# A change to a kernel

A Trainium2 kernel in raw Bass. Each change is traced through the code before it is run; then its result is given, and at the end why.

## The inputs

From the reference program:

~~~python
kernel_name = 'mk_flamingo_gated_d1_seqx_r8_09de60'
~~~

The reference program's inputs, by name, type and shape:

~~~text
x: float32 [8, 256, 256]
ctx_2048: float32 [8, 64, 256]
itok_Sx4_0_63: int32 [256, 4]
g_xattn: float32 [1]
g_ffn: float32 [1]
L0_xattn_desc_router: float32 [64, 256]
L0_xattn_W_q: float32 [256, 256]
L0_xattn_b_q: float32 [256]
L0_ffn_gate_W_packed: int32 [2048, 128]
L0_ffn_gate_scales: float32 [2048, 8]
L0_ffn_up_W_packed: int32 [2048, 128]
L0_ffn_up_scales: float32 [2048, 8]
L0_ffn_down_W_packed: int32 [256, 1024]
L0_ffn_down_scales: float32 [256, 64]
~~~

## The kernel

This version passes the check below. Parts that the changes do not touch are left out, as marked.

~~~python
from contextlib import ExitStack
import concourse.bass as bass
from concourse import mybir
ALU = mybir.AluOpType
ACT = mybir.ActivationFunctionType
AXIS = mybir.AxisListType
F32 = mybir.dt.float32
F32R = mybir.dt.float32r
BF16 = mybir.dt.bfloat16
I32 = mybir.dt.int32
U32 = mybir.dt.uint32
U8 = mybir.dt.uint8
F8E5 = mybir.dt.float8e5
P = 128
LN_EPS = 1e-5
MASKED = -3.0e38
GELU_CUBIC = 0.044715
GELU_SCALE = 0.7978845608028654
MAGNITUDES = 0x0E0E0E0E
SIGNS = 0x80808080 - (1 << 32)
FP4_SHIFT = 16384.0
def build_program(
# ... lines 23 to 38 left out
):
    BATCH, SEQ, D = x.shape
    SETS = ctx_sets.shape[1]
    PICKS = token_sets.shape[1]
    MLP = gate_packed.shape[0]
    KT = D // P
    HALVES = SEQ // P
    CB = 2
    CHUNKS = BATCH // CB
    ST = SEQ
    TOK = CB * ST
    UNITS = MLP // P
    STEPS = CHUNKS * UNITS
    PAIRS = UNITS // 2
    SECTIONS = ((0, 1), (1, 2), (2, 4), (4, 6), (6, 8))
    BLK = 32
    SEGS = 6
    CODES = SEGS * P
    NB = 2 * P // BLK
    GU = 4 * P
    RING = 2
    BANKS = 4
    LAG = 2
    SCORE_SCALE = float(D) ** -0.5
    assert KT == 2 and HALVES == 2 and UNITS == 16 and P == HALVES * SETS and down_packed.shape[0] == D
    (TURN, STATS_1, SCORE, PICK, WEIGH, ATTEND, ADD, CENTER, SPLIT_HI, SPLIT_LO) = range(10)
    FIRST_STEPS = ((1, 1, 2, 3, 5, 6, 7, 8, 9, 10), (8, 9, 9, 10, 11, 12, 13, 14, 15, 15))
    LATER_STEPS = ((0, 0, 1, 2, 3, 4, 5, 7, 8, 8), (6, 6, 7, 8, 9, 10, 11, 13, 14, 14))
    def at_out(c):
        return (8, 11) if c == CHUNKS - 1 else (12, 15)
    BY_BLOCKS = CB
    SQ = 32
    GROUPS = P // SQ
    x_v = x.rearrange("b (p h) d -> p b (h d)", h=HALVES)
    out_v = out.rearrange("b (p h) d -> p b (h d)", h=HALVES)
    ctx_v = ctx_sets.rearrange("b n d -> n b d")
    packed_rows = [w.rearrange("(r p v) j -> p r (v j)", p=P, v=2) for w in (gate_packed, up_packed)]
    packed_down = down_packed.rearrange("(a h) (r j) -> h a r j", a=KT, j=P)
    scale_rows = [s.rearrange("(r p v) b -> p r (v b)", p=P, v=2) for s in (gate_scales, up_scales)]
    scale_down = down_scales.rearrange("(a h) b -> h a b", a=KT)
    with ExitStack() as stack:
        def sb(name, shape, dt=F32):
            return stack.enter_context(nc.sbuf_tensor(name, shape, dt))
        def psum(name, shape):
            return stack.enter_context(nc.psum_tensor(name, shape, F32))
        def sem(name):
            return stack.enter_context(nc.semaphore(name))
        x_sb = sb("x_sb", [P, BATCH, HALVES * D])
        ctx_sb = sb("ctx_sb", [P, BATCH, D])
        tok_sb = sb("tok_sb", [P, HALVES, PICKS], I32)
        router_sb = sb("router_sb", [SETS, D])
# ... lines 90 to 99 left out
        half_gate = sb("half_gate", [P, 2])
        ident = sb("ident", [P, P])
        minus_half = sb("minus_half", [P, HALVES])
        stats_1 = sb("stats_1", [P, CB, HALVES, 6])
# ... lines 104 to 110 left out
        shift_2 = sb("shift_2", [P, CB, HALVES])
        x_t = sb("x_t", [P, CB, KT, ST])
        normed = sb("normed", [P, CB, HALVES, D])
        scores = sb("scores", [P, CB, HALVES, SETS])
# ... lines 115 to 119 left out
        probs = sb("probs", [P, CB, HALVES, SETS])
        probs_t = sb("probs_t", [P, CB, ST])
        out_t = sb("out_t", [P, KT, TOK])
        packed = sb("packed", [P, 2, 2, CODES], I32)
        scales_sb = sb("scales_sb", [P, PAIRS, SEGS, NB])
        down_scales_sb = sb("down_scales_sb", [P, KT, PAIRS, NB])
        code_bytes = sb("code_bytes", [P, 2, 2, CODES // 4], I32)
        magnitudes = sb("magnitudes", [P, 2 * CODES // 4], I32)
        code_bits = sb("code_bits", [P, 2, 2 * CODES // 4], I32)
        w_nat = sb("w_nat", [P, 2, 2 * CODES])
        w_hi = sb("w_hi", [P, UNITS, CODES], F32R)
        w_lo = sb("w_lo", [P, UNITS, CODES], F32R)
        xt_hi = sb("xt_hi", [P, 2, KT, TOK], F32R)
        xt_lo = sb("xt_lo", [P, 2, KT, TOK], F32R)
        act = sb("act", [P, RING, TOK])
        hits = act[:, 0, :].rearrange("p (k h n) -> p k h n", k=PICKS, h=HALVES)
        warm_src = act[:, 1, 0:P].bitcast(BF16)
        bq_wide = act[:, 1, P:P + KT * P].rearrange("p (k e) -> p k e", k=KT)
        wq_sb = out_t[:, 0, :].rearrange("p (k d) -> p k d", k=KT)
        act_hi = sb("act_hi", [P, RING, TOK], F32R)
        act_lo = sb("act_lo", [P, RING, TOK], F32R)
        ring_ps = psum("ring_ps", [P, BANKS, TOK])
        acc_ps = psum("acc_ps", [P, KT, TOK])
        att_ps = psum("att_ps", [P, CB, TOK])
        x_loaded = [sem(f"x_loaded{b}") for b in range(CB)]
        x_next_loaded = sem("x_next_loaded")
# ... lines 146 to 176 left out
        tile_turned = sem("tile_turned")
# ... lines 178 to 195 left out
        shift_2_ready = sem("shift_2_ready")
        var_2_ready = sem("var_2_ready")
        rstd_2_ready = sem("rstd_2_ready")
        normed_ready = sem("normed_ready")
        ln2_turned = sem("ln2_turned")
        xt_hi_ready = sem("xt_hi_ready")
        xt_lo_ready = sem("xt_lo_ready")
        gate_done = sem("gate_done")
        up_done = sem("up_done")
        cubic_done = sem("cubic_done")
        tanh_done = sem("tanh_done")
        squared = sem("squared")
        gated = sem("gated")
        inter_done = sem("inter_done")
        inter_hi = sem("inter_hi")
        inter_lo = sem("inter_lo")
        down_done = sem("down_done")
        acc_copied = sem("acc_copied")
        out_turned = sem("out_turned")
        out_ready = sem("out_ready")
        last_down = sem("last_down")
        last_lo = sem("last_lo")
        def next_sequences(c, n, stage):
            steps = FIRST_STEPS if c == 0 else LATER_STEPS
            return [(c + 1) * CB + i for i in range(CB) if c + 1 < CHUNKS and n == steps[i][stage]]
        def tile_of(u):
            return 3 * (u // 2) + u % 2
        def down_tile_of(u):
            return 3 * (u // 2) + 2
        def tiles_after_gate(n):
            return [tile_of(n + 2)] if n > 1 and n + 2 < UNITS else []
        def tiles_after_up(n):
            return [down_tile_of(2)] if n == 2 else []
        def tiles_after_down(n):
            return [down_tile_of(n + 2)] if n % 2 == 1 and n > 1 and n + 2 < UNITS else []
        BANK, BEFORE, holder = {}, {}, {}
        def place(what, bank):
            BANK[what], BEFORE[what] = bank, holder.get(bank)
            holder[bank] = what
# ... lines 235 to 255 left out
        def bank_of(kind, i):
            if kind == "tile" and i in (3, 4):
                return acc_ps[:, i - 3, :]
            return ring_ps[:, BANK[kind, i], :]
        def normed_bank(b):
            return acc_ps[:, b, :] if b < CB else att_ps[:, b % CB, :]
        block = stack.enter_context(nc.Block())
        @block.sync
        def _(sp):
            def load_x(b0, b1, done):
                sp.dma_start(x_sb[:, b0:b1, :], x_v[:, b0:b1, :]).then_inc(done, 16)
            def load_rows(i, m, queue):
                r0, r1 = SECTIONS[i]
                queue.dma_start(packed[:, r0 // 2 % 2, r0 % 2:r0 % 2 + r1 - r0, m * 2 * P:(m + 1) * 2 * P],
                                packed_rows[m][:, r0:r1, :]).then_inc(packed_loaded[i], 16)
            def load_down(i):
                r0, r1 = SECTIONS[i]
                for a in range(KT):
                    at = (4 + a) * P
                    sp.dma_start(packed[:, r0 // 2 % 2, r0 % 2:r0 % 2 + r1 - r0, at:at + P],
                                 packed_down[:, a, r0:r1, :]).then_inc(packed_loaded[i], 16)
            def load_blocks(b):
                if b == BY_BLOCKS:
                    sp.wait_ge(scores_done, b - 1)
                else:
                    sp.wait_ge(x_t_copied, b)
                for k in range(KT):
                    for g in range(GROUPS):
                        at = k * P + g * SQ
                        sp.dma_start(x_t[g * SQ:(g + 1) * SQ, 0, k, :].rearrange("p (t c) -> p t c", c=SQ),
                                     x[b, :, at:at + SQ].rearrange("(t p) c -> p t c", p=SQ)).then_inc(blocks_loaded, 16)
            def load_ctx(b0, b1, done):
                for h in range(HALVES):
                    sp.dma_start(ctx_sb[h * SETS:(h + 1) * SETS, b0:b1, :], ctx_v[:, b0:b1, :]).then_inc(done, 16)
            load_x(0, 1, x_loaded[0])
            sp.dma_start(bq_sb[:, :], b_q.rearrange("(k p) -> p k", p=P),
                         allow_slow_non_contiguous=True).then_inc(small_loaded, 16)
            load_rows(0, 0, sp)
            load_down(0)
            load_x(1, 2, x_loaded[1])
            sp.dma_start(down_scales_sb[:, :, :, :].rearrange("p a r b -> p a (r b)"),
                         scale_down).then_inc(down_scales_loaded, 16)
            load_ctx(0, CB, ctx_loaded)
            for i in (1, 2):
                for m in range(2):
                    load_rows(i, m, sp)
                load_down(i)
            load_x(CB, 2 * CB, x_next_loaded)
            load_ctx(CB, BATCH, ctx_rest_loaded)
            load_blocks(BY_BLOCKS)
            for i in (3, 4):
                sp.wait_ge(compacted, 2 * (i - 2))
                for m in range(2):
                    load_rows(i, m, sp)
                load_down(i)
            load_x(2 * CB, BATCH, x_rest_loaded)
            def store(b):
                sp.wait_ge(out_ready, b + 1)
                sp.dma_start(out_v[:, b, :], x_sb[:, b, :]).then_inc(stored, 16)
            for b in range(BY_BLOCKS + 1, BATCH - 1):
                load_blocks(b)
            for b in range(CB):
                store(b)
            load_blocks(BATCH - 1)
            for b in range(CB, BATCH):
                store(b)
            sp.wait_ge(stored, 16 * BATCH)
        @block.gpsimd
        def _(pool):
            pool.dma_start(tok_sb[:, :, :], token_sets.rearrange("(p h) k -> p h k", h=HALVES)).then_inc(tokens_loaded, 16)
            pool.memset(warm_src[:, :], 0.0).then_inc(warm_made, 1)
            pool.memset(ident[:, :], 0.0).then_inc(ident_made, 1)
            pool.iota(iota_i[:, :], [[1, SETS]], base=0, channel_multiplier=0).then_inc(iota_made, 1)
            pool.wait_ge(ident_made, 1)
            pool.affine_select(out=ident[:, :], in_=ident[:, :], compare_op=ALU.not_equal, fill=1.0, base=0,
                               pattern=[[-1, P]], channel_multiplier=1).then_inc(ident_made, 1)
            pool.memset(minus_half[:, :], -0.5).then_inc(minus_half_made, 1)
# ... lines 333 to 335 left out
            def root_1(b):
                pool.wait_ge(var_1_ready, b + 1)
                if b == 0:
                    pool.wait_ge(minus_half_made, 1)
                if b >= CB:
                    pool.wait_ge(scores_read, b - CB + 1)
                pool.tensor_tensor(rstd_1[:, b % CB, :], var_1[:, b % CB, :], minus_half[:, :],
                                   ALU.pow).then_inc(rstd_1_ready, 1)
            def root_2(b):
                pool.wait_ge(var_2_ready, b + 1)
                if b >= CB:
                    pool.wait_ge(normed_ready, HALVES * (b - CB + 1))
                pool.tensor_tensor(rstd_2[:, b % CB, :], var_2[:, b % CB, :], minus_half[:, :],
                                   ALU.pow).then_inc(rstd_2_ready, 1)
            def scale_rows_of(r, i):
                if r == 0 and i == 0:
                    pool.wait_ge(scales_loaded, 16 * 2)
                if i == 0:
                    pool.wait_ge(unpacked, r + 1)
                    if r >= 2:
                        pool.wait_ge(tile_turned, 3 * (r - 1))
                codes = code_bits[:, r % 2, :].bitcast(F8E5)[:, i * CODES:i * CODES + GU].rearrange(
                    "p (b k) -> p b k", k=BLK // 2)
                s = (scales_sb[:, r, 0:4, :].rearrange("p g b -> p (g b)").unsqueeze(2)
                     .to_broadcast([P, 4 * NB, BLK // 2]))
                pool.tensor_tensor(w_nat[:, r % 2, i * GU:(i + 1) * GU].rearrange("p (b k) -> p b k", k=BLK // 2),
                                   codes, s, ALU.mult).then_inc(scaled, 1)
            def scale_down_of(r):
                if r == 0:
                    pool.wait_ge(down_scales_placed, 1)
                codes = code_bits[:, r % 2, :].bitcast(F8E5).rearrange("p (i w) -> p i w", i=2)[:, :, GU:CODES].rearrange(
                    "p i (b k) -> p i b k", k=BLK // 2)
                s = (scales_sb[:, r, 4:6, :].rearrange("p a b -> p (a b)").unsqueeze(1).unsqueeze(3)
                     .to_broadcast([P, 2, 2 * NB, BLK // 2]))
                pool.tensor_tensor(w_nat[:, r % 2, 2 * GU:3 * GU].rearrange("p (i b k) -> p i b k", i=2, k=BLK // 2),
                                   codes, s, ALU.mult).then_inc(scaled, 1)
            def low_part(s):
                pool.wait_ge(inter_hi, s + 1)
                if s >= RING:
                    pool.wait_ge(down_done, s - RING + 1)
                pool.tensor_tensor(act_lo[:, s % RING, :], act[:, s % RING, :],
                                   act_hi[:, s % RING, :].bitcast(F32), ALU.subtract).then_inc(inter_lo, 1)
            pool.wait_ge(small_loaded, 16)
            pool.tensor_copy(bq_wide[:, :, :], bq_sb[:, :].unsqueeze(2).to_broadcast([P, KT, P])).then_inc(bq_spread, 1)
            pool.wait_ge(mask_made, 1)
            pool.tensor_tensor(hits[:, 0:2], hits[:, 0:2], hits[:, 2:4], ALU.add).then_inc(mask_made, 1)
            pool.wait_ge(mask_made, 2)
            pool.tensor_tensor(allowed[:, :, :], hits[:, 0], hits[:, 1], ALU.add).then_inc(mask_made, 1)
            root_1(0)
            root_1(1)
            scale_rows_of(0, 0)
            scale_rows_of(0, 1)
            root_2(0)
            scale_down_of(0)
            for i in range(2):
# ... lines 391 to 393 left out
            for i in range(2):
                scale_rows_of(2, i)
            for c in range(CHUNKS):
                for n in range(UNITS):
                    s = c * UNITS + n
                    if c == 0 and n % 2 == 1 and n > 1 and (n + 3) // 2 < PAIRS:
                        for i in range(2):
                            scale_rows_of((n + 3) // 2, i)
                    if s >= 1:
                        low_part(s - 1)
                    for b in next_sequences(c, n, STATS_1):
                        root_1(b)
                    for b in next_sequences(c, n, ADD):
                        root_2(b)
                    if c == 0 and n % 2 == 0 and 2 <= n and n // 2 + 1 < PAIRS:
                        scale_down_of(n // 2 + 1)
        @block.scalar
        def _(sc):
            sc.dma_start(wq_sb[:, :, :], w_q.rearrange("(k p) d -> p k d", p=P)).then_inc(wq_loaded, 16)
            sc.dma_start(router_sb[:, :], router).then_inc(router_loaded, 16)
            sc.dma_start(packed[:, 0, 0:1, 2 * P:4 * P], packed_rows[1][:, 0:1, :]).then_inc(packed_loaded[0], 16)
            for m in range(2):
                sc.dma_start(scales_sb[:, :, 2 * m:2 * m + 2, :],
                             scale_rows[m].rearrange("p r (v b) -> p r v b", v=2)).then_inc(scales_loaded, 16)
            def compact(r):
                for i, (r0, _) in enumerate(SECTIONS):
                    if r == r0:
                        sc.wait_ge(packed_loaded[i], 16 * 4)
                if r >= 2:
                    sc.wait_ge(unpacked, r - 1)
                sc.activation(code_bytes[:, r % 2, 1, :].bitcast(U8),
                              packed[:, r // 2 % 2, r % 2, :].bitcast(U8).rearrange("p (j b) -> p j b", b=4)[:, :, 0],
                              ACT.Copy).then_inc(compacted, 1)
            def rows_high(u):
                sc.wait_ge(tile_turned, tile_of(u) + 1)
                sc.activation(w_hi[:, u, 0:GU], bank_of("tile", tile_of(u)), ACT.Copy,
                              scale=FP4_SHIFT).then_inc(rows_hi, 1)
            def down_tile_high(r):
                k = 3 * r + 2
                sc.wait_ge(tile_turned, k + 1)
                tile = bank_of("tile", k)
                sc.activation(w_hi[:, 2 * r:2 * r + 2, GU:CODES], tile.rearrange("p (v w) -> p v w", v=2),
                              ACT.Copy, scale=FP4_SHIFT).then_inc(down_hi, 1)
            def tile_high(k):
                r, t = divmod(k, 3)
                if t < 2:
                    rows_high(2 * r + t)
                else:
                    down_tile_high(r)
            def x_t_out(b):
                sc.wait_ge(x_turned, b + 1)
                sc.activation(x_t[:, b % CB, :, :], att_ps[:, b % CB, :].rearrange("p (k t) -> p k t", k=KT), ACT.Copy).then_inc(x_t_copied, 1)
            def lead_out(b):
                sc.wait_ge(lead_ready, b + 1)
                for k, factor in enumerate((-0.5, 0.5)):
                    i = sc.activation(lead_tanh[:, b % CB, :, k], lead[:, b % CB, :], ACT.Tanh, scale=factor)
                i.then_inc(lead_tanh_ready, 1)
            def probs_out(b):
                sc.wait_ge(probs_turned, b + 1)
                if b == 0:
                    sc.wait_ge(gates_ready, 2)
                if b < CB:
                    sc.activation(probs_t[0:SETS, b, :], acc_ps[0:SETS, b, ST:2 * ST], ACT.Copy,
                                  scale=half_gate[0:SETS, 0:1]).then_inc(probs_copied, 1)
                else:
                    sc.activation(probs_t[:, b % CB, 0:P], att_ps[:, b % CB, 0:P], ACT.Copy,
                                  scale=half_gate[:, 0:1]).then_inc(probs_copied, 1)
            def x_out(b):
                sc.wait_ge(normed_ready, HALVES * (b + 1))
                sc.activation(x_sb[:, b, :], att_ps[:, b % CB, :], ACT.Copy).then_inc(x_copied, 1)
            def normalise(b):
                q = b % CB
                sc.wait_ge(shift_2_ready, b - CB + 1)
                sc.wait_ge(ln2_turned, b - CB + 1)
                for h in range(HALVES):
                    sc.activation(normed[:, q, h, :].rearrange("p (i j) -> p i j", i=2),
                                  x_sb[:, b, h * D:(h + 1) * D].rearrange("p (j i) -> p i j", i=2), ACT.Identity,
                                  bias=shift_2[:, q, h:h + 1], scale=rstd_2[:, q, h:h + 1]).then_inc(normed_ready, 1)
            def ln2_high(b):
                sc.wait_ge(ln2_turned, b + 1)
                at = b % CB * ST
                sc.activation(xt_hi[:, b // CB % 2, :, at:at + ST], normed_bank(b).rearrange("p (k t) -> p k t", k=KT),
                              ACT.Copy).then_inc(xt_hi_ready, 1)
            def acc_out(c, slices):
                sc.wait_ge(down_done, UNITS * (c + 1))
                if c > 0:
                    sc.wait_ge(out_turned, CB * c)
                for a in slices:
                    sc.activation(out_t[:, a, :], acc_ps[:, a, :], ACT.Copy, scale=half_gate[:, 1:2]).then_inc(acc_copied, 1)
            def square(s):
                sc.wait_ge(gate_done, s + 1)
                if s >= RING:
                    sc.wait_ge(inter_lo, s - RING + 1)
                sc.activation(act[:, s % RING, :], bank_of("gate", s), ACT.Square).then_inc(squared, 1)
            def tanh(s):
                sc.wait_ge(cubic_done, s + 1)
                sc.activation(act[:, s % RING, :], act[:, s % RING, :], ACT.Tanh,
                              scale=GELU_SCALE * GELU_CUBIC).then_inc(tanh_done, 1)
            def high_part(s):
                sc.wait_ge(inter_done, s + 1)
                if s >= RING:
                    sc.wait_ge(down_done, s - RING + 1)
                sc.activation(act_hi[:, s % RING, :], act[:, s % RING, :], ACT.Copy).then_inc(inter_hi, 1)
# ... lines 497 to 570 left out
        def _(dve):
            reached = {}
            def mark(done, ins):
                assert done not in reached
                reached[done] = len(reached) + 1
                ins.then_inc(attn, 1)
            def after(done):
                dve.wait_ge(attn, reached[done])
            def half(b, h):
                return x_sb[:, b, h * D:(h + 1) * D]
            def turn_blocks(b):
                dve.wait_ge(blocks_loaded, 16 * KT * GROUPS * (b - BY_BLOCKS + 1))
                dve.wait_ge(scores_done, b)
                dve.transpose(x_t[:, 1, :, :].rearrange("p k t -> p (k t)"),
                              x_t[:, 0, :, :].rearrange("p k t -> p (k t)")).then_inc(x_t_copied, 1)
            def input_stats(b):
                if b < CB:
                    dve.wait_ge(x_loaded[b], 16)
                elif b == CB:
                    dve.wait_ge(x_next_loaded, 16)
                elif b == 2 * CB:
                    dve.wait_ge(x_rest_loaded, 16)
                for h in range(HALVES):
                    mark(("stats", b, h), dve.bn_stats(stats_1[:, b % CB, h, :], half(b, h)))
            def input_variance(b):
                for h in range(HALVES):
                    after(("stats", b, h))
                    mark(("moments", b, h), dve.bn_aggr(moments_1[:, b % CB, h, :], stats_1[:, b % CB, h, :]))
                after(("moments", b, HALVES - 1))
                dve.tensor_scalar(var_1[:, b % CB, :], moments_1[:, b % CB, :, 1], LN_EPS, None,
                                  ALU.add).then_inc(var_1_ready, 1)
            def read_scores(b):
                q = b % CB
                dve.wait_ge(scores_done, b + 1)
                dve.wait_ge(rstd_1_ready, b + 1)
                for h in range(HALVES):
                    i = dve.scalar_tensor_tensor(scores[:, q, h, :], att_ps[:, q, h * SETS:(h + 1) * SETS],
                                                 rstd_1[:, q, h:h + 1], score_bias[:, h, :], ALU.mult, ALU.add)
                i.then_inc(scores_read, 1)
            def find_top(b):
                q = b % CB
                dve.wait_ge(scores_read, b + 1)
                for h in range(HALVES):
                    i = dve.max(top8[:, q, h, :], scores[:, q, h, :])
                mark(("top8", b), i)
            def find_lead(b):
                q = b % CB
                after(("top8", b))
                dve.tensor_tensor(lead[:, q, :], top8[:, q, :, 1], top8[:, q, :, 0], ALU.subtract).then_inc(lead_ready, 1)
            def find_where(b):
                q = b % CB
                for h in range(HALVES):
                    i = dve.max_index(top8_at[:, q, h, :], top8[:, q, h, :], scores[:, q, h, :])
                mark(("top8_at", b), i)
                after(("top8_at", b))
                mark(("picked", b), dve.tensor_tensor(
                    picked[:, q], iota_i[:, :].unsqueeze(1).unsqueeze(1).to_broadcast([P, HALVES, 2, SETS]),
                    top8_at[:, q, :, 0:2].unsqueeze(3).to_broadcast([P, HALVES, 2, SETS]), ALU.is_equal))
            def weigh(b):
                q = b % CB
                dve.wait_ge(lead_tanh_ready, b + 1)
                after(("picked", b))
                mark(("weighed", b), dve.scalar_tensor_tensor(
                    picked[:, q], lead_tanh[:, q].unsqueeze(3).to_broadcast([P, HALVES, 2, SETS]), 1.0, picked[:, q],
                    ALU.add, ALU.mult))
                after(("weighed", b))
                dve.tensor_tensor(probs[:, q, :, :], picked[:, q, :, 0], picked[:, q, :, 1], ALU.add).then_inc(probs_ready, 1)
            def add_attention(b):
                dve.wait_ge(attended, b + 1)
                x_now = x_sb[:, b, :].rearrange("p (h d) -> p h d", h=HALVES)
                mark(("x_updated", b), dve.tensor_tensor(x_now, att_ps[:, :, 0:D], x_now, ALU.add))
            def update_stats(b):
                q = b % CB
                if b < CB:
                    dve.wait_ge(attended, b + 1)
                else:
                    after(("x_updated", b))
                for h in range(HALVES):
                    x_now = att_ps[:, q, h * D:(h + 1) * D] if b < CB else half(b, h)
                    mark(("stats_2", b, h), dve.bn_stats(stats_2[:, q, h, :], x_now))
            def update_variance(b):
                q = b % CB
                for h in range(HALVES):
                    after(("stats_2", b, h))
                    mark(("moments_2", b, h), dve.bn_aggr(moments_2[:, q, h, :], stats_2[:, q, h, :]))
                after(("moments_2", b, HALVES - 1))
                dve.tensor_scalar(var_2[:, q, :], moments_2[:, q, :, 1], LN_EPS, None, ALU.add).then_inc(var_2_ready, 1)
            def normalise(b):
                q = b % CB
                dve.wait_ge(rstd_2_ready, b + 1)
                for h in range(HALVES):
                    dve.tensor_scalar(normed[:, q, h, :].rearrange("p (i j) -> p i j", i=2),
                                      att_ps[:, q, h * D:(h + 1) * D].rearrange("p (j i) -> p i j", i=2),
                                      moments_2[:, q, h, 0:1], rstd_2[:, q, h:h + 1],
                                      ALU.subtract, ALU.mult).then_inc(normed_ready, 1)
            def find_shift(b):
                q = b % CB
                dve.wait_ge(rstd_2_ready, b + 1)
                dve.scalar_tensor_tensor(shift_2[:, q, :], moments_2[:, q, :, 0], -1.0, rstd_2[:, q, :],
                                         ALU.mult, ALU.mult).then_inc(shift_2_ready, 1)
            def ln2_low(b):
                dve.wait_ge(xt_hi_ready, b + 1)
                at = b % CB * ST
                dve.tensor_tensor(xt_lo[:, b // CB % 2, :, at:at + ST],
                                  normed_bank(b).rearrange("p (k t) -> p k t", k=KT),
                                  xt_hi[:, b // CB % 2, :, at:at + ST].bitcast(F32), ALU.subtract).then_inc(xt_lo_ready, 1)
            def add_output(b):
                dve.wait_ge(out_turned, b + 1)
                dve.tensor_tensor(x_sb[:, b, :], att_ps[:, b % CB, :], x_sb[:, b, :], ALU.add).then_inc(out_ready, 1)
            def unpack(r, stage):
                both = code_bytes[:, r % 2, :, :].rearrange("p i w -> p (i w)")
                if stage == 0:
                    dve.wait_ge(compacted, r + 1)
                    dve.tensor_scalar(code_bytes[:, r % 2, 0, :], code_bytes[:, r % 2, 1, :], 4, None,
                                      ALU.logical_shift_left).then_inc(lined_up, 1)
                elif stage == 1:
                    dve.wait_ge(lined_up, 2 * r + 1)
                    if r > 0:
                        dve.wait_ge(unpacked, r)
                    dve.tensor_scalar(magnitudes[:, :], both, 3, MAGNITUDES, ALU.logical_shift_right,
                                      ALU.bitwise_and).then_inc(lined_up, 1)
                else:
                    dve.wait_ge(lined_up, 2 * r + 2)
                    if r >= 2:
                        dve.wait_ge(scaled, 3 * (r - 1))
                    dve.scalar_tensor_tensor(code_bits[:, r % 2, :], both, SIGNS, magnitudes[:, :], ALU.bitwise_and,
                                             ALU.bitwise_or).then_inc(unpacked, 1)
            def rows_low(u):
                dve.wait_ge(rows_hi, u + 1)
                dve.scalar_tensor_tensor(w_lo[:, u, 0:GU], bank_of("tile", tile_of(u)), FP4_SHIFT,
                                         w_hi[:, u, 0:GU].bitcast(F32), ALU.mult, ALU.subtract).then_inc(rows_lo, 1)
            def down_tile_low(r):
                dve.wait_ge(down_hi, r + 1)
                dve.scalar_tensor_tensor(w_lo[:, 2 * r:2 * r + 2, GU:CODES],
                                         bank_of("tile", 3 * r + 2).rearrange("p (v w) -> p v w", v=2), FP4_SHIFT,
                                         w_hi[:, 2 * r:2 * r + 2, GU:CODES].bitcast(F32), ALU.mult,
                                         ALU.subtract).then_inc(down_lo, 1)
            def tiles_low(tiles):
                for k in tiles:
                    r, t = divmod(k, 3)
                    if t < 2:
                        rows_low(2 * r + t)
                    else:
                        down_tile_low(r)
            def cubic(s):
                dve.wait_ge(squared, s + 1)
                a = act[:, s % RING, :]
                dve.scalar_tensor_tensor(a, a, 1.0 / GELU_CUBIC, bank_of("gate", s), ALU.add,
                                         ALU.mult).then_inc(cubic_done, 1)
            def gated_of(s):
                dve.wait_ge(tanh_done, s + 1)
                a = act[:, s % RING, :]
                dve.scalar_tensor_tensor(a, a, 1.0, bank_of("gate", s), ALU.add, ALU.mult).then_inc(gated, 1)
            def inter_of(s):
                dve.wait_ge(up_done, s + 1)
                dve.wait_ge(gated, s + 1)
                a = act[:, s % RING, :]
                dve.tensor_tensor(a, a, bank_of("up", s), ALU.mult).then_inc(inter_done, 1)
# ... lines 729 to 733 left out
            for e in range(KT):
                dve.tensor_scalar(wq_sb[:, e, :], wq_sb[:, e, :], wq_mean_neg[:, e:e + 1], None,
                                  ALU.add).then_inc(wq_centered, 1)
            dve.wait_ge(iota_made, 1)
            dve.wait_ge(tokens_loaded, 16)
# ... lines 739 to 791 left out
            for c in range(CHUNKS):
                for n in range(UNITS):
# ... lines 794 to 818 left out
                        update_stats(b)
                        update_variance(b)
                    for b in next_sequences(c, n, WEIGH):
                        weigh(b)
                    if c == 0 and n % 2 == 0 and n > 0 and n // 2 + 2 < PAIRS:
                        for stage in range(3):
                            unpack(n // 2 + 2, stage)
                    for b in next_sequences(c, n, TURN):
                        turn_blocks(b)
                    for b in next_sequences(c, n, STATS_1):
                        input_stats(b)
                        input_variance(b)
                    if c > 0 and n in at_out(c):
                        add_output((c - 1) * CB + at_out(c).index(n))
            s = STEPS - 1
            dve.wait_ge(up_done, s + 1)
            dve.wait_ge(gated, s + 1)
            for i in range(CB):
                half = slice(i * ST, (i + 1) * ST)
                dve.tensor_tensor(act[:, s % RING, half], act[:, s % RING, half], bank_of("up", s)[:, half],
                                  ALU.mult).then_inc(inter_done, 1)
            dve.wait_ge(down_done, s - RING + 1)
            for i in range(CB):
                half = slice(i * ST, (i + 1) * ST)
                dve.wait_ge(inter_hi, s + 1 + i)
                dve.tensor_tensor(act_lo[:, s % RING, half], act[:, s % RING, half],
                                  act_hi[:, s % RING, half].bitcast(F32), ALU.subtract).then_inc(last_lo, 1)
            for i in range(CB):
                b = (CHUNKS - 1) * CB + i
                dve.wait_ge(last_down, i + 1)
                dve.scalar_tensor_tensor(x_sb[:, b, :], acc_ps[:, i, :], half_gate[:, 1:2], x_sb[:, b, :],
                                         ALU.mult, ALU.add).then_inc(out_ready, 1)
        @block.tensor
        def _(pe):
            def warm(times):
                for _ in range(times):
                    pe.matmul(ring_ps[:, 0, 0:2 * P], warm_src[:, 0:P], warm_src[:, :], start=True, stop=True)
            def turn_router():
                pe.wait_ge(router_loaded, 16)
                for k in range(KT):
                    i = pe.transpose(acc_ps[:, 0, k * SETS:(k + 1) * SETS], router_sb[:, k * P:(k + 1) * P],
                                     ident[0:SETS, 0:SETS])
                i.then_inc(router_turned, 1)
            def fold_router():
                pe.wait_ge(router_copied, 1)
                pe.wait_ge(wq_centered, KT)
                for k in range(KT):
                    for e in range(KT):
                        i = pe.matmul(acc_ps[:, 1, k * SETS:(k + 1) * SETS], wq_sb[:, e, k * P:(k + 1) * P],
                                      router_t[:, e, :], start=(e == 0), stop=(e == KT - 1))
                i.then_inc(score_w_done, 1)
            def fold_bias():
                pe.wait_ge(bq_spread, 1)
                for e in range(KT):
                    i = pe.matmul(acc_ps[:, 0, KT * SETS:(KT + 1) * SETS], bq_wide[:, e, :], router_t[:, e, :],
                                  start=(e == 0), stop=(e == KT - 1))
                i.then_inc(bias_done, 1)
            def attention_bank(b):
                pe.wait_ge(xt_lo_ready, b - CB + 1)
                pe.wait_ge(var_2_ready, b)
                if b < 2 * CB:
                    pe.wait_ge(x_copied, b - CB + 1)
                if b >= 3 * CB:
                    pe.wait_ge(out_ready, b - 3 * CB + 1)
            def turn_x(b):
                if b == 0:
                    pe.wait_ge(ident_made, 2)
                pe.wait_ge(x_loaded[b], 16)
                for h in range(HALVES):
                    for k in range(KT):
                        at = k * ST + h * P
                        i = pe.transpose(att_ps[:, b % CB, at:at + P],
                                         x_sb[:, b, h * D + k * P:h * D + (k + 1) * P], ident[:, :])
                i.then_inc(x_turned, 1)
            def score(b):
                pe.wait_ge(x_t_copied, b + 1)
                if b == 0:
                    pe.wait_ge(score_w_copied, 1)
                if b >= BY_BLOCKS:
                    attention_bank(b)
                for h in range(HALVES):
                    for k in range(KT):
                        turned = x_t[:, 1, k, h::HALVES] if b >= BY_BLOCKS else x_t[:, b % CB, k, h * P:(h + 1) * P]
                        i = pe.matmul(att_ps[:, b % CB, h * SETS:(h + 1) * SETS], turned,
                                      score_w[:, k, :], start=(k == 0), stop=(k == KT - 1))
                i.then_inc(scores_done, 1)
            def add_x(b):
                pe.wait_ge(scores_read, b + 1)
                pe.matmul(att_ps[:, b % CB, :], ident[:, :], x_sb[:, b, :], start=True, stop=False)
            def turn_probs(b):
                pe.wait_ge(probs_ready, b + 1)
                if b == 0:
                    pe.wait_ge(router_copied, 1)
                if b < CB:
                    for h in range(HALVES):
                        i = pe.transpose(acc_ps[0:SETS, b, ST + h * P:ST + (h + 1) * P], probs[:, b, h, :], ident[:, :])
                else:
                    i = pe.transpose(att_ps[:, b % CB, 0:P], probs[:, b % CB, :, :].rearrange("p h n -> p (h n)"),
                                     ident[:, :])
                i.then_inc(probs_turned, 1)
            def attend_first(b):
                pe.wait_ge(probs_copied, b + 1)
                if b == 0:
                    pe.wait_ge(ctx_loaded, 16 * HALVES)
                for h in range(HALVES):
                    i = pe.matmul(att_ps[:, b, h * D:(h + 1) * D], probs_t[0:SETS, b, h * P:(h + 1) * P],
                                  ctx_sb[0:SETS, b, :], start=False, stop=(h == HALVES - 1))
                i.then_inc(attended, 1)
            def attend(b):
                pe.wait_ge(probs_copied, b + 1)
                if b == CB:
                    pe.wait_ge(ctx_rest_loaded, 16 * HALVES)
                    pe.wait_ge(x_copied, CB)
                pe.wait_ge(xt_lo_ready, b)
                if b >= 3 * CB:
                    pe.wait_ge(out_ready, (b // CB - 2) * CB)
                for h in range(HALVES):
                    sets = slice(h * SETS, (h + 1) * SETS)
                    i = pe.matmul(att_ps[:, h, 0:D], probs_t[sets, b % CB, 0:P], ctx_sb[sets, b, :], start=True, stop=True)
                i.then_inc(attended, 1)
            def turn_normed(b):
                for h in range(HALVES):
                    pe.wait_ge(normed_ready, HALVES * b + h + 1)
                    for k in range(KT):
                        at = k * ST + h * P
                        i = pe.transpose(normed_bank(b)[:, at:at + P], normed[:, b % CB, h, k * P:(k + 1) * P], ident[:, :])
                i.then_inc(ln2_turned, 1)
            def bank_free(kind, i):
                before = BEFORE.get((kind, i))
                if before is None:
                    return
                what, j = before
                if what == "gate":
# ... lines 952 to 954 left out
                elif j % 3 < 2:
                    pe.wait_ge(rows_lo, 2 * (j // 3) + j % 3 + 1)
                else:
                    pe.wait_ge(down_lo, j // 3 + 1)
            def turn_tile(k):
                r, t = divmod(k, 3)
                pe.wait_ge(scaled, 3 * r + (2 if t < 2 else 3))
                bank_free("tile", k)
                for o in range(4):
                    if t < 2:
                        m, i2 = divmod(o, 2)
                        at = i2 * GU + (2 * m + t) * P
                    else:
                        at = 2 * GU + o * P
                    i = pe.transpose(bank_of("tile", k)[:, o * P:(o + 1) * P], w_nat[:, r % 2, at:at + P], ident[:, :])
                i.then_inc(tile_turned, 1)
            def project(c, n, m, into, tok=slice(0, TOK)):
                first, last = True, (KT - 1, 2)
                for k in range(KT):
                    w = slice(m * D + k * P, m * D + (k + 1) * P)
                    for j, (wt, xt) in enumerate(((w_hi, xt_hi), (w_lo, xt_hi), (w_hi, xt_lo))):
                        i = pe.matmul(into[:, tok], wt[:, n, w], xt[:, c % 2, k, tok], start=first, stop=(k, j) == last)
                        first = False
                return i
            def gate(s):
                c, n = divmod(s, UNITS)
                if c == 0:
                    pe.wait_ge(rows_lo, n + 1)
                elif n == 0:
                    pe.wait_ge(xt_lo_ready, CB * (c + 1))
                bank_free("gate", s)
                project(c, n, 0, bank_of("gate", s)).then_inc(gate_done, 1)
            def up(s):
                c, n = divmod(s, UNITS)
                bank_free("up", s)
                project(c, n, 1, bank_of("up", s)).then_inc(up_done, 1)
            def down(s):
# ... lines 992 to 997 left out
                if n == 0 and c > 0:
                    pe.wait_ge(acc_copied, KT * c)
                for part in range(3):
                    if part == 2:
                        pe.wait_ge(inter_lo, s + 1)
                    for a in range(KT):
                        wt = w_lo if part == 1 else w_hi
                        h = act_lo[:, s % RING, :] if part == 2 else act_hi[:, s % RING, :]
                        i = pe.matmul(acc_ps[:, a, :], wt[:, n, GU + a * P:GU + (a + 1) * P], h,
                                      start=(n == 0 and part == 0), stop=(n == UNITS - 1 and part == 2))
                i.then_inc(down_done, 1)
            def down_turned(s, seqs, parts):
                n = s % UNITS
                for part in parts:
                    for i in seqs:
                        for h in range(HALVES):
                            t = (i * HALVES + h) * P
                            lhs = act_lo if part == 2 else act_hi
                            wt = w_lo if part == 1 else w_hi
                            ins = pe.matmul(acc_ps[:, i, h * D:(h + 1) * D], lhs[:, s % RING, t:t + P], wt[:, n, GU:CODES],
                                            start=(n == 0 and part == 0 and h == 0),
                                            stop=(n == UNITS - 1 and part == 2 and h == HALVES - 1))
                return ins
            def down_last_chunk(s):
                pe.wait_ge(inter_hi, s + 1)
                if s % UNITS == 0:
                    pe.wait_ge(acc_copied, KT * (CHUNKS - 1))
                down_turned(s, range(CB), (0, 1))
                pe.wait_ge(inter_lo, s + 1)
                down_turned(s, range(CB), (2,)).then_inc(down_done, 1)
            def down_last_step():
                s = STEPS - 1
                for i in range(CB):
                    pe.wait_ge(inter_hi, s + 1 + i)
                    down_turned(s, (i,), (0, 1))
                    pe.wait_ge(last_lo, i + 1)
                    down_turned(s, (i,), (2,)).then_inc(last_down, 1)
            def turn_output(b):
                pe.wait_ge(acc_copied, KT * (b // CB + 1))
                if b // CB + 2 < CHUNKS:
                    pe.wait_ge(xt_lo_ready, b + 2 * CB + 1)
                    pe.wait_ge(var_2_ready, (b // CB + 3) * CB)
                for h in range(HALVES):
                    for a in range(KT):
                        at = h * D + a * P
                        t = (b % CB * HALVES + h) * P
                        i = pe.transpose(att_ps[:, b % CB, at:at + P], out_t[:, a, t:t + P], ident[:, :])
                i.then_inc(out_turned, 1)
            pe.wait_ge(warm_made, 1)
            warm(14)
            turn_x(0)
            turn_router()
            fold_router()
            fold_bias()
            score(0)
            turn_x(1)
            add_x(0)
            score(1)
            warm(8)
            turn_probs(0)
# ... lines 1058 to 1064 left out
            turn_tile(2)
            first_half, second_half = slice(0, ST), slice(ST, TOK)
            pe.wait_ge(xt_lo_ready, 1)
            for kind, u in (("gate", 0), ("up", 0), ("gate", 1)):
                if kind == "gate":
                    pe.wait_ge(rows_lo, u + 1)
                bank_free(kind, u)
                project(0, u, 0 if kind == "gate" else 1, bank_of(kind, u), first_half)
            turn_normed(1)
            turn_tile(3)
            pe.wait_ge(xt_lo_ready, 2)
            for kind, u, done in (("gate", 0, gate_done), ("up", 0, up_done), ("gate", 1, gate_done)):
                project(0, u, 0 if kind == "gate" else 1, bank_of(kind, u), second_half).then_inc(done, 1)
            turn_tile(4)
            up(1)
            for c in range(CHUNKS):
                for n in range(UNITS):
# ... lines 1082 to 1089 left out
                    for b in next_sequences(c, n, ATTEND):
                        turn_probs(b)
                    if c == 0 and n >= 2:
                        for k in tiles_after_up(n):
                            turn_tile(k)
                    if LAG <= s < (CHUNKS - 1) * UNITS + LAG:
                        down(s - LAG)
                    elif s >= LAG:
                        down_last_chunk(s - LAG)
                    for b in next_sequences(c, n, SCORE):
                        score(b)
                    for b in next_sequences(c, n, ATTEND):
                        attend(b)
                    for b in next_sequences(c, n, CENTER):
                        turn_normed(b)
                    if c == 0:
                        for k in tiles_after_down(n):
                            turn_tile(k)
                    if c > 0 and n in at_out(c):
                        turn_output((c - 1) * CB + at_out(c).index(n))
            for s in range(STEPS - LAG, STEPS - 1):
                down_last_chunk(s)
            down_last_step()
_INS = ["x", "ctx_2048", "itok_Sx4_0_63", "g_xattn", "g_ffn", "L0_xattn_desc_router", "L0_xattn_W_q", "L0_xattn_b_q",
        "L0_ffn_gate_W_packed", "L0_ffn_gate_scales", "L0_ffn_up_W_packed", "L0_ffn_up_scales",
        "L0_ffn_down_W_packed", "L0_ffn_down_scales"]
_OUTS = [((8, 256, 256), "float32")]
def kernel(**inputs):
    import numpy as _np
    import concourse.bacc as _bacc
    from concourse import mybir as _mybir
    from concourse.bass_utils import run_bass_kernel_spmd as _run
    nc = _bacc.Bacc("TRN2", target_bir_lowering=False, num_devices=1)
    arrays, args = {}, []
    for name in _INS:
        a = _np.ascontiguousarray(inputs[name])
        arrays[f"in_{name}_dram"] = a
        args.append(nc.dram_tensor(f"in_{name}_dram", a.shape, _mybir.dt.from_np(a.dtype), kind="ExternalInput").ap())
    for i, (shape, dtype) in enumerate(_OUTS):
        dt = _mybir.dt.from_np(_np.dtype(dtype))
        args.append(nc.dram_tensor(f"out_{i}_dram", shape, dt, kind="ExternalOutput").ap())
    build_program(nc, *args)
    r = _run(nc, [arrays], core_ids=[0])
    got = tuple(r.results[0][f"out_{i}_dram"] for i in range(len(_OUTS)))
    return got[0]
~~~

## The check

Each version is built for the chip and then run in the instruction-level simulator with its race detector on. The run must end, and the outputs must be finite and agree with the reference within bounds. A version can fail by a data race, a semaphore race, a deadlock, NaN or inf, wrong values, a read of memory that it has not written, or a refusal by the build. The simulator fills memory that was never written with NaN and refuses most reads of bytes that still belong to an earlier tile. The race detector takes semaphore waits and drains, with what follows from them, as order. Queue order serves between TensorE's matmuls and transposes, except in the row-tile case below; on another engine it does not order a compute instruction's write after an earlier compute instruction's read, whatever the distance. It also counts as data races, when nothing orders them, two engines on one PSUM bank and 32-partition quadrant, reads included; two matmuls from different row tiles of one tiling mode into one bank and quadrant; and two Pool instructions in which different Q7 cores both read or both write the same 16 partitions, the cores being counted from each operand's start partition. A wait on an engine's compute instruction covers its earlier compute instructions. Most reads of SBUF or PSUM bytes last written under another tensor's name are refused, padding included.

## Change 1, to the kernel above

~~~diff
--- before.py
+++ after.py
@@ -64,8 +64,8 @@
     (TURN, STATS_1, SCORE, PICK, WEIGH, ATTEND, ADD, CENTER, SPLIT_HI, SPLIT_LO) = range(10)
     FIRST_STEPS = ((1, 1, 2, 3, 5, 6, 7, 8, 9, 10), (8, 9, 9, 10, 11, 12, 13, 14, 15, 15))
     LATER_STEPS = ((0, 0, 1, 2, 3, 4, 5, 7, 8, 8), (6, 6, 7, 8, 9, 10, 11, 13, 14, 14))
-    def at_out(c):
-        return (8, 11) if c == CHUNKS - 1 else (12, 15)
+    OUT_TURN = (2, 3)
+    OUT_ADD = (8, 10)
     BY_BLOCKS = CB
     SQ = 32
     GROUPS = P // SQ
@@ -129,6 +129,9 @@
         w_nat = sb("w_nat", [P, 2, 2 * CODES])
         w_hi = sb("w_hi", [P, UNITS, CODES], F32R)
         w_lo = sb("w_lo", [P, UNITS, CODES], F32R)
+        out_blocks = [w_nat[:, i, 0:HALVES * D].rearrange("p (h a g c) -> p h a g c", h=HALVES, a=KT, g=GROUPS)
+                      for i in range(CB)]
+        out_tokens = [w_nat[:, i, HALVES * D:2 * HALVES * D] for i in range(CB)]
         xt_hi = sb("xt_hi", [P, 2, KT, TOK], F32R)
         xt_lo = sb("xt_lo", [P, 2, KT, TOK], F32R)
         act = sb("act", [P, RING, TOK])
@@ -212,6 +215,7 @@
         down_done = sem("down_done")
         acc_copied = sem("acc_copied")
         out_turned = sem("out_turned")
+        out_moved = [sem(f"out_moved{i}") for i in range(CB)]
         out_ready = sem("out_ready")
         last_down = sem("last_down")
         last_lo = sem("last_lo")
@@ -312,12 +316,26 @@
             def store(b):
                 sp.wait_ge(out_ready, b + 1)
                 sp.dma_start(out_v[:, b, :], x_sb[:, b, :]).then_inc(stored, 16)
-            for b in range(BY_BLOCKS + 1, BATCH - 1):
+            def move_out(b):
+                sp.wait_ge(out_turned, b + 1)
+                moved = out_tokens[b % CB].rearrange("p (ha g c) -> p ha g c", g=GROUPS, c=SQ)
+                turned = out_blocks[b % CB].rearrange("p h a g c -> p (h a) g c")
+                for g in range(GROUPS):
+                    for t in range(GROUPS):
+                        sp.dma_start(moved[t * SQ:(t + 1) * SQ, :, g, :],
+                                     turned[g * SQ:(g + 1) * SQ, :, t, :]).then_inc(out_moved[b % CB], 16)
+            for b in range(BY_BLOCKS + 1, 2 * CB + 1):
                 load_blocks(b)
-            for b in range(CB):
-                store(b)
-            load_blocks(BATCH - 1)
-            for b in range(CB, BATCH):
+            for c in range(1, CHUNKS):
+                if c + 1 < CHUNKS:
+                    load_blocks((c + 1) * CB + 1)
+                for i in range(CB):
+                    move_out((c - 1) * CB + i)
+                if c + 2 < CHUNKS:
+                    load_blocks((c + 2) * CB)
+                for i in range(CB):
+                    store((c - 1) * CB + i)
+            for b in range((CHUNKS - 1) * CB, BATCH):
                 store(b)
             sp.wait_ge(stored, 16 * BATCH)
         @block.gpsimd
@@ -375,6 +393,9 @@
                     pool.wait_ge(down_done, s - RING + 1)
                 pool.tensor_tensor(act_lo[:, s % RING, :], act[:, s % RING, :],
                                    act_hi[:, s % RING, :].bitcast(F32), ALU.subtract).then_inc(inter_lo, 1)
+            def add_output(b):
+                pool.wait_ge(out_moved[b % CB], 16 * GROUPS * GROUPS * (b // CB + 1))
+                pool.tensor_tensor(x_sb[:, b, :], out_tokens[b % CB], x_sb[:, b, :], ALU.add).then_inc(out_ready, 1)
             pool.wait_ge(small_loaded, 16)
             pool.tensor_copy(bq_wide[:, :, :], bq_sb[:, :].unsqueeze(2).to_broadcast([P, KT, P])).then_inc(bq_spread, 1)
             pool.wait_ge(mask_made, 1)
@@ -407,6 +428,8 @@
                         root_2(b)
                     if c == 0 and n % 2 == 0 and 2 <= n and n // 2 + 1 < PAIRS:
                         scale_down_of(n // 2 + 1)
+                    if c > 0 and n in OUT_ADD:
+                        add_output((c - 1) * CB + OUT_ADD.index(n))
         @block.scalar
         def _(sc):
             sc.dma_start(wq_sb[:, :, :], w_q.rearrange("(k p) d -> p k d", p=P)).then_inc(wq_loaded, 16)
@@ -674,9 +697,16 @@
                 dve.tensor_tensor(xt_lo[:, b // CB % 2, :, at:at + ST],
                                   normed_bank(b).rearrange("p (k t) -> p k t", k=KT),
                                   xt_hi[:, b // CB % 2, :, at:at + ST].bitcast(F32), ALU.subtract).then_inc(xt_lo_ready, 1)
-            def add_output(b):
-                dve.wait_ge(out_turned, b + 1)
-                dve.tensor_tensor(x_sb[:, b, :], att_ps[:, b % CB, :], x_sb[:, b, :], ALU.add).then_inc(out_ready, 1)
+            def turn_output(b):
+                dve.wait_ge(acc_copied, KT * (b // CB + 1))
+                if b < CB:
+                    dve.wait_ge(tile_turned, 3 * PAIRS)
+                else:
+                    dve.wait_ge(out_moved[b % CB], 16 * GROUPS * GROUPS * (b // CB))
+                at = b % CB * ST
+                dve.transpose(out_blocks[b % CB].rearrange("p h a g c -> p a h g c"),
+                              out_t[:, :, at:at + ST].rearrange("p a (h g c) -> p a h g c", h=HALVES, c=SQ)
+                              ).then_inc(out_turned, 1)
             def unpack(r, stage):
                 both = code_bytes[:, r % 2, :, :].rearrange("p i w -> p (i w)")
                 if stage == 0:
@@ -828,8 +858,8 @@
                     for b in next_sequences(c, n, STATS_1):
                         input_stats(b)
                         input_variance(b)
-                    if c > 0 and n in at_out(c):
-                        add_output((c - 1) * CB + at_out(c).index(n))
+                    if c > 0 and n in OUT_TURN:
+                        turn_output((c - 1) * CB + OUT_TURN.index(n))
             s = STEPS - 1
             dve.wait_ge(up_done, s + 1)
             dve.wait_ge(gated, s + 1)
@@ -878,8 +908,6 @@
                 pe.wait_ge(var_2_ready, b)
                 if b < 2 * CB:
                     pe.wait_ge(x_copied, b - CB + 1)
-                if b >= 3 * CB:
-                    pe.wait_ge(out_ready, b - 3 * CB + 1)
             def turn_x(b):
                 if b == 0:
                     pe.wait_ge(ident_made, 2)
@@ -930,8 +958,6 @@
                     pe.wait_ge(ctx_rest_loaded, 16 * HALVES)
                     pe.wait_ge(x_copied, CB)
                 pe.wait_ge(xt_lo_ready, b)
-                if b >= 3 * CB:
-                    pe.wait_ge(out_ready, (b // CB - 2) * CB)
                 for h in range(HALVES):
                     sets = slice(h * SETS, (h + 1) * SETS)
                     i = pe.matmul(att_ps[:, h, 0:D], probs_t[sets, b % CB, 0:P], ctx_sb[sets, b, :], start=True, stop=True)
@@ -1032,17 +1058,6 @@
                     down_turned(s, (i,), (0, 1))
                     pe.wait_ge(last_lo, i + 1)
                     down_turned(s, (i,), (2,)).then_inc(last_down, 1)
-            def turn_output(b):
-                pe.wait_ge(acc_copied, KT * (b // CB + 1))
-                if b // CB + 2 < CHUNKS:
-                    pe.wait_ge(xt_lo_ready, b + 2 * CB + 1)
-                    pe.wait_ge(var_2_ready, (b // CB + 3) * CB)
-                for h in range(HALVES):
-                    for a in range(KT):
-                        at = h * D + a * P
-                        t = (b % CB * HALVES + h) * P
-                        i = pe.transpose(att_ps[:, b % CB, at:at + P], out_t[:, a, t:t + P], ident[:, :])
-                i.then_inc(out_turned, 1)
             pe.wait_ge(warm_made, 1)
             warm(14)
             turn_x(0)
@@ -1105,8 +1120,6 @@
                     if c == 0:
                         for k in tiles_after_down(n):
                             turn_tile(k)
-                    if c > 0 and n in at_out(c):
-                        turn_output((c - 1) * CB + at_out(c).index(n))
             for s in range(STEPS - LAG, STEPS - 1):
                 down_last_chunk(s)
             down_last_step()
~~~

### Trace

1. Hunks in order.
 - `at_out` gives way to `OUT_TURN = (2, 3)` and `OUT_ADD = (8, 10)`.
 - `out_blocks` and `out_tokens` are views of `w_nat`, columns 0:512 and 512:1024 of slots 0 and 1.
 - Two semaphores, `out_moved[0..1]`, are new.
 - SP gains `move_out` (16 SBUF-to-SBUF DMAs per sequence) and a new order of `load_blocks`, moves and stores.
 - Pool gains `add_output`, on `x_sb` and `out_moved`.
 - DVE loses `add_output` and gains `turn_output` (a transpose of `out_t` into `out_blocks`).
 - PE loses `turn_output` and two `out_ready` waits.

2. Shapes: BATCH 8, D 256, CB 2, CHUNKS 4, TOK 512, CODES 768. A `w_nat` slot holds 1536 floats, so 1024 fit and SBUF does not grow. `h a g c` = 2·2·4·32 = 512. All views carry the name `w_nat`, so no tensor aliases another.

3. Do the values land right? The existing `turn_blocks` fixes the meaning of a DVE transpose: each 32x32 block is turned in its place. So `out_blocks[g*32+p', h, a, t, c] = out_t[g*32+c, a, at+h*128+t*32+p']`, since output and input are both walked in the order a, h, g, c.
 `move_out` then writes `moved[t*SQ:(t+1)*SQ, :, g, :]` from `turned[g*SQ:(g+1)*SQ, :, t, :]`. That gives partition t*32+p', column (h,a)*128+g*32+c, the feature a*128+g*32+c of the token in column at+h*128+t*32+p' of `out_t`. The removed PE code put `out_t[:, a, t:t+P]` at `h*D + a*P`: the same place. The 16 (g,t) pairs cover 128x512 once.

4. Is the transpose operand legal? Output steps are a 128, h 256, g 32, c 1, four free dims at most; the Trainium skill names a 4-D tensor layout with the partitions apart. The input is contiguous over (h g c). Both are fp32 in SBUF with the innermost run 32. Partitions come from dim 0. The existing call passes flat operands, so acceptance of the deeper pattern by the builder is a residual doubt, with no printed line against it. The DMAs have partition as dim 0, then ha step 128 and a contiguous run of 32 floats. Pool's add is SBUF only, all starting at partition 0.

5. Who still uses `w_nat` at the first turn? DVE waits `tile_turned, 3 * PAIRS` = 24. The tile calls: `tiles_after_gate` for n=2..13 gives the row tiles of units 4..15; `tiles_after_up` gives tile 5; `tiles_after_down` for odd n=3..13 gives 8,11,...,23; tiles 0 to 4 come before. That is 24, all in chunk 0. The last PE read is covered, and by each tile's `scaled` wait so are Pool's writes. SP's later write of columns 512:1024 follows `out_turned`, hence this wait.

6. Slot reuse. For b=2, DVE waits `out_moved[0]` >= 16·4·4·1 = 256, so the DMA reads of `out_blocks` for b=0 have landed. For b=4 it waits 512. Could `out_tokens` be overwritten by `move_out(2)` while Pool still reads it for b=0? `move_out` itself waits only on `out_turned`. SP's order in the loop, however, is move 0,1; store 0,1; move 2,3, and `store` has `sp.wait_ge(out_ready, b + 1)`. That wait stands before the next move, so the question closes there. Within a sequence the moves write disjoint bytes.

7. Counts on `out_moved`. Each sequence adds 16·16 = 256. Pool's wait for 256 could be met early only by DMAs of b=2, which need `out_turned` 3, from an instruction that itself waited for 256. Partial completions therefore cannot mix. The last values are 768 for b=4 and b=5.

8. `out_ready` now has two incrementing engines: Pool for b=0..5, DVE for 6 and 7. Could DVE's increment meet `store(5)`, waiting for 6? Pool's `add_output(5)` is at c=3, n=10. Later Pool `low_part` calls feed PE through `inter_lo`, and `down_last_chunk` waits for `inter_lo` of later steps before `last_down`. DVE waits `last_down` first. A wait on an engine's compute instruction covers its earlier compute instructions, so the order holds.

9. `x_sb` on Pool. For b=0 and 1, the scalar `x_out` wrote it; `acc_copied` covers that, DVE waits on it, `out_turned` passes it to SP, and `out_moved` to Pool. PE's `add_x` read is covered by `down_done`. For b>=2, DVE's `add_attention` and `update_stats` precede `turn_output` in DVE's order, and the scalar `normalise` read is covered by `acc_copied`. The store follows `out_ready`.

10. `out_t`: `acc_out(c)` waits `out_turned, CB * c`, now raised by DVE after its read. At c=1 it needs 2, the turns of b=0 and 1; at c=2 it needs 4. Each `turn_output` waits 2·(b//2+1) `acc_copied`, both slices.

11. Removed waits on `att_ps`. Output no longer uses those banks. `score(b)` keeps `xt_lo_ready` >= b-1 for its own bank's last reader (b-2) and `var_2_ready` >= b for `add_attention(b-1)`, which reads both banks. `attend(b)` keeps `xt_lo_ready` >= b, covering both banks, plus `probs_copied`. For b=6: `xt_lo_ready` 5 and `var_2_ready` 6 in `score`, then 6 in `attend`. Nothing unprotected appears.

12. SP's order against progress: loads 3, 4; c=1: load 5, move 0,1, load 6, store 0,1; c=2: load 7, move 2,3, store 2,3; c=3: move 4,5, store 4,5; then 6,7. Each sequence is loaded once. DVE turns b=4 at (1,0), 5 at (1,6), 6 at (2,0), 7 at (2,6).
 Load 5 waits for 5 = turn of 4, at (1,0). The moves wait for (1,2) and (1,3). Load 6 waits for (1,6). Pool adds at (1,8) and (1,10), whose moves were issued before. Load 7 waits for (2,0) and is needed at (2,6). No cycle through SP.

13. Can DVE block at (c,2) on `acc_copied`? The final `down` of chunk c-1 is PE's step s=16c+1. The scalar loop calling `acc_out` is left out, as are parts of DVE's loop. The printed `down` code makes PE wait for `acc_copied` at step n=2, so in the passing code `acc_out` cannot depend on PE work after that. Whether a scalar instruction ahead of it needs a DVE step after n=2 cannot be seen. No printed line shows such a cycle.

14. Weighing: layout, reuse, counts and removed waits close. The riskiest new access is the DMA write into `out_tokens` against Pool's read of the previous chunk, closed by `sp.wait_ge(out_ready, b + 1)` in `store`. The remaining doubts are the unseen place of `acc_out` and the builder's view of the multi-dim transpose. The forecast is a pass.

Verdict before the run: it passes the check (chance of passing: 77 in 100).

### Result

The version passed the check. It also gave the right result on a Trainium2 chip.

## Why change 1 passed

A near version failed with a semaphore race:

~~~text
SemaphoreRace: Pool (I-416) waits for semaphore $176 out_moved >= 256, which can be met by SP (I-120) (incremented it to 16), SP (I-121) (incremented it to 32), SP (I-122) (incremented it to 48), SP (I-123) (incremented it to 64), SP (I-124) (incremented it to 80), SP (I-125) (incremented it to 96), SP (I-126) (incremented it to 112), SP (I-127) (incremented it to 128), SP (I-128) (incremented it to 144), SP (I-129) (incremented it to 160), SP (I-130) (incremented it to 176), SP (I-131) (incremented it to 192), SP (I-132) (incremented it to 208), SP (I-133) (incremented it to 224), SP (I-134) (incremented it to 240), SP (I-135) (incremented it to 256) and also by SP (I-137) (incremented it t [cut]
~~~

From that version to this one:

~~~diff
--- before.py
+++ after.py
@@ -216,5 +216,5 @@
         acc_copied = sem("acc_copied")
         out_turned = sem("out_turned")
-        out_moved = sem("out_moved")
+        out_moved = [sem(f"out_moved{i}") for i in range(CB)]
         out_ready = sem("out_ready")
         last_down = sem("last_down")
@@ -324,5 +324,5 @@
                     for t in range(GROUPS):
                         sp.dma_start(moved[t * SQ:(t + 1) * SQ, :, g, :],
-                                     turned[g * SQ:(g + 1) * SQ, :, t, :]).then_inc(out_moved, 16)
+                                     turned[g * SQ:(g + 1) * SQ, :, t, :]).then_inc(out_moved[b % CB], 16)
             for b in range(BY_BLOCKS + 1, 2 * CB + 1):
                 load_blocks(b)
@@ -395,5 +395,5 @@
                                    act_hi[:, s % RING, :].bitcast(F32), ALU.subtract).then_inc(inter_lo, 1)
             def add_output(b):
-                pool.wait_ge(out_moved, 16 * GROUPS * GROUPS * (b + 1))
+                pool.wait_ge(out_moved[b % CB], 16 * GROUPS * GROUPS * (b // CB + 1))
                 pool.tensor_tensor(x_sb[:, b, :], out_tokens[b % CB], x_sb[:, b, :], ALU.add).then_inc(out_ready, 1)
             pool.wait_ge(small_loaded, 16)
@@ -703,5 +703,5 @@
                     dve.wait_ge(tile_turned, 3 * PAIRS)
                 else:
-                    dve.wait_ge(out_moved, 16 * GROUPS * GROUPS * (b - CB + 1))
+                    dve.wait_ge(out_moved[b % CB], 16 * GROUPS * GROUPS * (b // CB))
                 at = b % CB * ST
                 dve.transpose(out_blocks[b % CB].rearrange("p h a g c -> p a h g c"),
~~~

The riskiest point is counting DMA completions. `move_out` queues 16 DMAs per sequence, each adding 16, 256 in all. SP waits only on `out_turned` between the moves of b=0 and b=1, not for the first set to land.

In the near version both sets raised one `out_moved`. The message shows Pool's wait for 256, which I-120 to I-135 can meet, and also I-137, likely the first DMA of b=1. A mixture could reach 256 with b=0 bytes still missing.

The rule comes from the message and the Trainium skill's page "DMA: Bandwidth & Descriptors": DMAs finish independently, and two in flight must not share a semaphore whose count is read as the first one's completion.

Here `.then_inc(out_moved[b % CB], 16)` separates the neighbours. The next sequence on the same semaphore is b+2. Its DMAs follow `out_turned`, raised by a DVE instruction behind `dve.wait_ge(out_moved[b % CB], 16 * GROUPS * GROUPS * (b // CB))`, which is 256 for b=2 and 512 for b=4. So all 256 of the earlier set have arrived. Overwriting `out_tokens` is held off by `sp.wait_ge(out_ready, b + 1)` in `store`, before the next chunk's moves.

The trace in hindsight. Step 7 decided it: 16·16 = 256 per sequence, and same-semaphore sequences are ordered by DVE's wait. One phrase there is false: "only by DMAs of b=2". The DMAs of b=4 also raise `out_moved[0]`; they follow DVE's wait for 512, so the conclusion stands. Step 7 does not spell out that b=0 and b=1 are in flight together, which is what the two semaphores separate.

Two other counts recompute: 24 tiles, final values 768. Step 5's tiles 0 and 1, its use of `tiles_after_gate` in the PE loop, and step 13's place of `acc_out` rest on left-out lines. The pass settles step 4's doubt over the builder and step 13's over a cycle; the chip's right result bears on the transpose layout too.

To carry over. When a change queues several DMA sets, check whether a wait for one set's total can be filled by partial completions of another in flight; give sets that overlap separate semaphores, and order reuse behind the earlier full count.
